# Two-layer graph transformer attention over an edge list with skip connections

A Trainium2 kernel in raw Bass, and a series of changes to it. Each change is traced through the code, then its result is given.

The kernel runs two attention layers, with 4 and 2 heads, over 3,125 nodes and 103,125 edges. `mask_and_projections` builds a mask from edge counts in `NBAT` batches, stores it through SP to `mask_scratch`, and meanwhile scales the first layer's weights and computes its K and V. `projections2` computes K and V of the second layer, and `attention` works through tiles of 125 rows in each layer. Every phase is a block of five engine queues, and explicit semaphores order all traffic between them. Class `Scales` derives scale factors from exponent bits and counts its scaled weights, bias row and bias columns on `s_scaled`.

## The inputs

The reference program's inputs, by name, type and shape:

~~~text
x: float32 [3125, 128]
src: int32 [103125]
dst: int32 [103125]
L0_gnn_Wq1: float32 [128, 512]
L0_gnn_bq1: float32 [512]
L0_gnn_Wk1: float32 [128, 512]
L0_gnn_bk1: float32 [512]
L0_gnn_Wv1: float32 [128, 512]
L0_gnn_bv1: float32 [512]
L0_gnn_Ws1: float32 [128, 512]
L0_gnn_bs1: float32 [512]
L0_gnn_Wq2: float32 [512, 256]
L0_gnn_bq2: float32 [256]
L0_gnn_Wk2: float32 [512, 256]
L0_gnn_bk2: float32 [256]
L0_gnn_Wv2: float32 [512, 256]
L0_gnn_bv2: float32 [256]
L0_gnn_Ws2: float32 [512, 128]
L0_gnn_bs2: float32 [128]
~~~

## The kernel

This version passes the check below. Parts that the changes do not touch are left out, as marked.

~~~python
import math
from contextlib import ExitStack
import concourse.bass as bass
import concourse.mybir as mybir
F32 = mybir.dt.float32
F16 = mybir.dt.float16
BF16 = mybir.dt.bfloat16
I32 = mybir.dt.int32
ALU = mybir.AluOpType
ACT = mybir.ActivationFunctionType
AX = mybir.AxisListType
N = 3125
TP = 125
NT = N // TP
C = 128
H1, H2 = 4, 2
E = 103125
CE = 125
NCH = E // CE
CG = 11
CP = NCH // CG
PT = 4
PW = PT * TP
PIECES = [(a, min(a + PW, N)) for a in range(0, N, PW)]
NP = len(PIECES)
JW = 4 * C
JPIECES = [(a, min(a + JW, N)) for a in range(0, N, JW)]
FB = 16
CUTS = ((0, 512), (512, 1024), (1024, 1536), (1536, 2048), (2048, 2432), (2432, 2816), (2816, N))
HALVES = ((0, 1), (2, 3))
ND = 4
NQ = len(CUTS) - ND
EXP_PARTS = ((0, 1), (2, 3), (4, 5, 6))
LEAD = 5
NORM_GROUPS = ((0, 12), (12, 23), (23, NT))
STORES_AT = {(14, 0): ((0, 6),), (14, 1): ((6, 12),), (24, 1): ((12, 18),), (NT, 0): ((18, 23), (23, NT))}
NORMS_AT = {(13, h, k): (6 * h + k - 1,) for h in range(2) for k in range(1, 7)}
NORMS_AT.update({(24, h, k): tuple(range(12 + 6 * h + k - 1, min(23, 12 + 6 * h + k))) for h in range(2) for k in range(1, 7)})
ROW_SPLIT = ((0, 112), (112, TP))
WD = 6
CB = 150
CA = -(-N // CB)
ROWS = WD * CA
WB = 6
KW = 2
PAIR = 2
BIG = 1.5 * 2.0 ** 23
NBAT = -(-N // (WD * WB))
WG = 5
NWP = WG * C
SLOTS = KW * C
PER_BANK = 512 // CB
BANKS_PER = WB // PER_BANK
PAIRS = 2
LARGEST_AFTER, LISTS_AFTER, BOUNDS_AT, SCALE_AFTER, ROOT_AT, KV_FROM, CHECK_AFTER = 1, 5, 4, 7, 8, 15, 17
LISTS_AT = (9, 10, 12, 13)
HOTS = 3
LOGS = 4
UNIT_BANKS = 3
SOON = 4
LOG_SPLIT = ((0, 112), (112, ROWS))
SLOW = 3
MID = 1600.0
FAR = 300.0
STEEP = 2.0 ** 100
NO_COUNT = 2.0 ** -60
SCALE = float(C) ** -0.5
TINY = 1e-30
NO_EDGE = 1e28
P_UP = 2.0 ** 14
LOG_P_UP = math.log(P_UP)
V_UP = 2.0 ** 12
EXPONENT = 0x7F800000
INVERSE = 254 << 23
EPS_DENOM = 1e-16
EPS_NORM = 1e-5
def wait(eng, sem, value):
    if not (isinstance(value, int) and value <= 0):
        eng.wait_ge(sem, value)
def blocks_in(cut):
    return range(cut[0] // C, -(-cut[1] // C))
def width_of(b):
    return min(C, N - b * C)
def build(nc, x, src, dst, Wq1, bq1, Wk1, bk1, Wv1, bv1, Ws1, bs1,
          Wq2, bq2, Wk2, bk2, Wv2, bv2, Ws2, bs2, out):
    mask_dram = nc.dram_tensor("mask_scratch", (NBAT * WB * WD, CA * CB), F32, kind="Internal").ap()
    hT_dram = nc.dram_tensor("hT_scratch", (C, H1, N), F32, kind="Internal").ap()
    with ExitStack() as ctx:
        def sb(name, shape, dt=F32):
            return ctx.enter_context(nc.sbuf_tensor(name, shape, dt))
        ident = sb("ident", [C, C])
        s_seen = ctx.enter_context(nc.semaphore("wait_seen"))
        h_max = sb("h_max", [C, H1, NT, 1])
        with ExitStack() as lay:
            def sb1(name, shape, dt=F32):
                return lay.enter_context(nc.sbuf_tensor(name, shape, dt))
# ... lines 97 to 111 left out
        with ExitStack() as lay:
            def sb2(name, shape, dt=F32):
                return lay.enter_context(nc.sbuf_tensor(name, shape, dt))
# ... lines 115 to 127 left out
class Scales:
    def __init__(self, nc, sb, sem, layer, H, KC, W, v_row, bias_cols, v_back, abs_w, up, bank, ident):
        self.nc, self.H, self.KC, self.W = nc, H, KC, W
        self.v_row, self.cols = v_row, bias_cols
        self.v_back, self.abs_w, self.bank, self.ident = v_back, abs_w, bank, ident
        self.top = sb(f"feature_max{layer}", [C, KC])
        self.top_b = sb(f"feature_max_b{layer}", [C, KC, C])
        self.abs_rows = sb(f"bias_rows{layer}", [C, 3, H * C])
        self.up = up
        names = ("abs_weights", "feature_bounds", "bounds_summed", "ratio", "root", "scales", "scale_columns", "scaled")
        (self.s_abs, self.s_top, self.s_bound, self.s_ratio, self.s_root, self.s_up, self.s_colp, self.s_scaled) = (
            sem(f"{n}_ready{layer}") for n in names)
    def magnitudes(self, act):
        for i in range(3):
            act.activation(self.abs_w[:, i, :, :], self.W[i][:, :, :], ACT.Abs).then_inc(self.s_abs, 1)
            act.activation(self.abs_rows[:, i, :], self.v_row[:, :] if i == 2 else self.abs_rows[:, i, :], ACT.Abs).then_inc(self.s_abs, 1)
    def root(self, act):
        act.wait_ge(self.s_ratio, 1)
        act.activation(self.up[:, 0, :], self.up[:, 0, :], ACT.Sqrt).then_inc(self.s_root, 1)
    def bounds(self, pe):
        pe.wait_ge(self.s_abs, 6)
# ... lines 149 to 152 left out
                                 start=k == 0, stop=k == self.KC - 1)
            last.then_inc(self.s_bound, 1)
    def columns(self, pe):
        pe.wait_ge(self.s_up, 1)
        for i in range(2):
            for h in range(self.H):
                n = i * self.H + h
                last = pe.matmul(self.bank[4][:, n:n + 1], self.up[0:1, i, h * C:(h + 1) * C], self.ident[0:1, 0:1],
                                 start=True, stop=True)
        last.then_inc(self.s_colp, 1)
    def largest(self, dve, link, features):
        link(dve.tensor_reduce(self.top[:, :], features, AX.XY, ALU.max, apply_absolute_value=True))
        dve.tensor_copy(self.top_b[:, :, :], self.top[:, :].unsqueeze(2).broadcast_to([C, self.KC, C])
                        ).then_inc(self.s_top, 1)
    def power(self, dve, link, to, of):
        link(dve.tensor_scalar(to.bitcast(I32), of.bitcast(I32), EXPONENT, None, ALU.bitwise_and))
    def inverse(self, dve, link, to, of, sem=None):
        link(dve.tensor_scalar(to.bitcast(I32), of.bitcast(I32), -1, INVERSE, ALU.mult, ALU.add), sem)
    def scale(self, dve, link):
        self.scale_bounds(dve, link)
        self.scale_weights(dve, link)
        self.multiply_weights(dve)
        self.scale_columns(dve, link)
    def scale_bounds(self, dve, link):
        up, bound, H = self.up, self.abs_rows, self.H
        for i in range(3):
            dve.wait_ge(self.s_bound, i + 1)
            ins = dve.scalar_tensor_tensor(bound[:, i, :], self.bank[i][:, 0:H * C], TINY, bound[:, i, :], ALU.max, ALU.add)
        link(ins)
        self.power(dve, link, up[:, 0, :], bound[:, 0, :])
        self.inverse(dve, link, up[:, 0, :], up[:, 0, :])
        dve.tensor_tensor(up[:, 0, :], bound[:, 1, :], up[:, 0, :], ALU.mult).then_inc(self.s_ratio, 1)
        self.power(dve, link, self.v_back[:, :], bound[:, 2, :])
        self.inverse(dve, link, up[:, 2, :], self.v_back[:, :])
        dve.tensor_scalar(self.v_back[:, :], self.v_back[:, :], 1.0 / (V_UP * P_UP), None, ALU.mult)
        link(dve.tensor_scalar(up[:, 2, :], up[:, 2, :], V_UP, None, ALU.mult))
    def scale_weights(self, dve, link):
        up, H = self.up, self.H
        dve.wait_ge(self.s_root, 1)
        self.power(dve, link, up[:, 0, :], up[:, 0, :])
        self.inverse(dve, link, up[:, 1, :], up[:, 0, :], self.s_up)
    def multiply_weights(self, eng):
        up, H = self.up, self.H
        eng.wait_ge(self.s_up, 1)
        for i in (0, 2, 1):
            w = self.W[i]
            factor = up[:, i, :].unsqueeze(1).broadcast_to([C, self.KC, H * C])
            eng.tensor_tensor(w[:, :, :], w[:, :, :], factor, ALU.mult).then_inc(self.s_scaled, 1)
        eng.tensor_tensor(self.v_row[:, :], self.v_row[:, :], up[:, 2, :], ALU.mult).then_inc(self.s_scaled, 1)
    def scale_columns(self, dve, link):
        H = self.H
        dve.wait_ge(self.s_colp, 1)
        self.wait_rows(dve)
        for i in range(2):
            b = self.cols[i]
            dve.tensor_tensor(b[:, :], b[:, :], self.bank[4][:, i * H:(i + 1) * H], ALU.mult).then_inc(self.s_scaled, 1)
        self.wait_scaled(dve)
    def wait_weights(self, eng):
        eng.wait_ge(self.s_scaled, 2)
    def wait_rows(self, eng):
        eng.wait_ge(self.s_scaled, 4)
    def wait_scaled(self, eng):
        eng.wait_ge(self.s_scaled, 6)
def mask_and_projections(nc, x, src, dst, Wk, bk, Wv, bv, Wq, bq, Ws, bs,
                         ident, L, mask_dram):
    xT, KT, V = L["featT"], L["KT"], L["V"]
    with ExitStack() as ctx:
        def sb(name, shape, dt=F32):
            return ctx.enter_context(nc.sbuf_tensor(name, shape, dt))
        def sem(name):
            return ctx.enter_context(nc.semaphore(name))
        Wk_sb, Wv_sb = sb("Wk1_sb", [C, 1, H1 * C]), sb("Wv1_sb", [C, 1, H1 * C])
        bk_sb, bv_sb = sb("bk1_sb", [C, H1]), sb("bv1_sb", [C, H1 * C])
        abs_w = sb("abs_w1", [C, 3, 1, H1 * C])
        k_room = L["K_room"][:, :].bitcast(F32)
        xres = k_room[0:TP, 0:NT * C].rearrange("p (t c) -> p t c", c=C)
        up_at = (H1 - 1) * N
        up = k_room[:, up_at:up_at + 3 * H1 * C].rearrange("c (i n) -> c i n", i=3)
        minus = sb("minus_ident", [C, C], F16)
        hot = sb("hot", [C, HOTS, PAIR * WB * KW * (ROWS + CB)], BF16)
        rel = sb("rel", [C, 2, NWP * KW, 2], F16)
        row_iota, col_iota = sb("row_iota", [C, ROWS], F16), sb("col_iota", [C, CB], F16)
        log = sb("log", [ROWS, LOGS, WB * CB])
        zeros = sb("zeros", [1, 512], BF16)
        pick = sb("pick", [96, C], BF16)
# ... lines 238 to 240 left out
        bias_high = [k_room[0:96, bias_at + (2 + i) * 256:bias_at + (3 + i) * 256].bitcast(BF16) for i in range(2, 4)]
        tiny = sb("tiny", [ROWS, 1])
        last_i, last = sb("last_i", [CP, CG], I32), sb("last", [CP, CG])
        first_dst = sb("first_dst", [CP, NWP], F16)
# ... lines 245 to 249 left out
        def late(t0, n, dt):
            return V[:, t0:t0 + n, :, :, :].rearrange("p t h a c -> p (t h a c)").bitcast(dt)
        below = V[0:CP, 0:7, :, :, :].rearrange("p t h a c -> p (t h a c)").bitcast(BF16)[:, 0:CG * NWP
                                                                   ].rearrange("p (g w) -> p g w", g=CG)
        got = [late(10, 3, I32)[:, 0:WG * SLOTS], late(13, 3, I32)[:, 0:WG * SLOTS]]
        digit = late(16, 3, F32)[:, 0:WG * SLOTS]
        row_v, col_v = late(19, 3, F32)[:, 0:WG * SLOTS], late(22, 3, F32)[:, 0:WG * SLOTS]
        probe = late(7, 2, I32)[:, 0:WG * CE]
# ... lines 258 to 267 left out
        SH = WB * ROWS + CB
        slow_rows = [hot_flat[:, i * SH:i * SH + WB * ROWS] for i in range(2 * SLOW)]
        slow_cols = [hot_flat[:, i * SH + WB * ROWS:(i + 1) * SH] for i in range(2 * SLOW)]
        banks = ctx.enter_context(nc.psum_tensor("mask_banks", [C, 8, 512], F32))
# ... lines 272 to 296 left out
        XG = 4
        x_groups = [range(a, min(a + XG, NT)) for a in range(0, NT, XG)]
        EG = 6
        e_groups = [(w, g, min(g + EG, CG)) for w in range(2) for g in range(0, CG, EG)]
        EB, LIST_BANKS, CHUNK_BANK = (5, 6), (7, 4), 4
        LOG_STORED = 16 * len(LOG_SPLIT)
        HALF = PAIR * WB * KW * ROWS
        CONSTS = 9
        KU = H1 * NP
        UNITS = KU + NT
        def window_values(kind, n):
            return rel[:, kind, n * C * KW:(n + 1) * C * KW, :].rearrange("e (w k) two -> e w k two", k=KW)
# ... lines 309 to 328 left out
        LAST_AT = NBAT - 2
# ... lines 330 to 339 left out
        with nc.Block() as block:
            @block.sync
            def _(sp):
                with nc.allow_non_contiguous_dma("the last destination of each chunk"):
                    sp.dma_start(last_i[:, :], dst.rearrange("(p g e) -> p g e", p=CP, g=CG)[:, :, CE - 1:CE]
                                 .rearrange("p g one -> p (g one)")).then_inc(s_last, 16)
                for r0, r1 in ROW_SPLIT:
                    sp.dma_start(xres[r0:r1, :, :], x.rearrange("(t p) c -> p t c", p=TP)[r0:r1, :, :]).then_inc(s_x, 16)
                for ends in s_got:
                    sp.wait_ge(ends[0], 16)
                sp.dma_start(Wk_sb[:, 0, :], Wk).then_inc(s_wk, 16)
                sp.dma_start(L["Wq"][:, 0, :], Wq).then_inc(s_wk, 16)
                sp.dma_start(Wv_sb[:, 0, :], Wv).then_inc(s_wk, 16)
                for i, b in enumerate((bk, bq)):
                    sp.dma_start(scales.abs_rows[:, i, :], b.partition_broadcast(C)).then_inc(s_rows, 16)
                sp.dma_start(bv_sb[:, :], bv.partition_broadcast(C)).then_inc(s_rows, 16)
                with nc.allow_non_contiguous_dma("small bias columns"):
                    sp.dma_start(bk_sb[:, :], bk.rearrange("(h c) -> c h", c=C)).then_inc(s_bias, 16)
                    sp.dma_start(L["bq"][:, :], bq.rearrange("(h c) -> c h", c=C)).then_inc(s_bias, 16)
                sp.dma_start(L["bs"][:, :], bs.partition_broadcast(TP)).then_inc(s_late, 16)
                sp.dma_start(L["Ws"][:, 0, :], Ws).then_inc(s_late, 16)
                blocks = mask_dram.rearrange("(w j) (a b) -> (j a) w b", j=WD, b=CB)
                for b in range(NBAT):
                    sp.wait_ge(s_log, PAIRS + b + 1)
                    for r0, r1 in LOG_SPLIT:
                        sp.dma_start(blocks[r0:r1, WB * b:WB * (b + 1), :],
                                     log[r0:r1, b % LOGS, :].rearrange("p (w b) -> p w b", b=CB)
                                     ).then_inc(s_stored[b % LOGS], 16)
                for i in range(LOGS):
                    sp.wait_ge(s_stored[i], LOG_STORED * len(range(i, NBAT, LOGS)))
            @block.scalar
            def _(act):
# ... lines 372 to 379 left out
                def unit(m, part):
                    psum, *to = unit_parts(m)
                    act.wait_ge((s_up, s_lowp)[part], m + 1)
                    kind, t = order[m]
                    if kind == "V" and part == 0:
                        act.wait_ge(s_pad, 1)
                    if kind == "K":
                        h = t // NP
                        if h == H1 - 1:
                            act.wait_ge(s_parts, 6)
                        ins = act.activation(to[part], psum, ACT.Identity, bias=bk_sb[:, h:h + 1])
                    else:
# ... lines 392 to 402 left out
                for b in range(NBAT):
# ... lines 404 to 407 left out
                    if b == KV_FROM:
                        scales.wait_scaled(act)
                    logarithm(b)
                    if b in unit_of:
# ... lines 412 to 437 left out
            def _(pool):
# ... lines 439 to 448 left out
                pool.memset(tiny[:, :], NO_COUNT).then_inc(s_const, 1)
                pool.iota(row_iota[:, :], [[1, ROWS]], base=0, channel_multiplier=0,
                          allow_small_or_imprecise_dtypes=True).then_inc(s_const, 1)
                pool.iota(col_iota[:, :], [[1, CB]], base=0, channel_multiplier=0,
                          allow_small_or_imprecise_dtypes=True).then_inc(s_const, 1)
                pool.wait_ge(s_chunk, 1)
                def load_probe(n):
                    pool.indirect_dma_start(probe[:, n * CE:(n + 1) * CE], None, dst.rearrange("(c e) -> c e", e=CE),
                                            bass.IndirectOffsetOnAxis(ap=chunk_i[:, n:n + 1], axis=0)).then_inc(s_probe[n], 16)
                def load_slots(n):
                    for which, ends in enumerate((dst, src)):
                        pool.indirect_dma_start(got[which][:, n * SLOTS:(n + 1) * SLOTS], None,
                                                ends.rearrange("(e one) -> e one", one=1),
                                                bass.IndirectOffsetOnAxis(ap=start_i[:, n:n + 1], axis=0)
                                                ).then_inc(s_got[which][n], 16)
                load_probe(0)
                pool.wait_ge(s_chunk, 2)
                load_probe(1)
                pool.wait_ge(s_start, 1)
                load_slots(0)
                for n in range(2, WG):
                    load_probe(n)
                pool.wait_ge(s_start, 2)
                for n in range(1, WG):
                    load_slots(n)
                pool.wait_ge(s_ident, 1)
                pool.tensor_scalar(minus[:, :], ident[:, :], -1.0, None, ALU.mult).then_inc(s_minus, 1)
                pool.wait_ge(scales.s_bound, 3)
                pool.iota(batch_iota, [[1, WB * ROWS]], base=0, channel_multiplier=0,
                          allow_small_or_imprecise_dtypes=True).then_inc(s_const, 1)
                pool.iota(base, [[-WB * ROWS, NBAT]], base=0, channel_multiplier=0,
                          allow_small_or_imprecise_dtypes=True).then_inc(s_const, 1)
                pool.memset(pick[:, :], 0.0).then_inc(s_part, 1)
                pool.wait_ge(s_part, 1)
                for i in range(3):
                    pool.memset(pick[32 * i:32 * i + 1, :], 1.0).then_inc(s_parts, 1)
                pool.wait_ge(s_parts, 3)
                scales.multiply_weights(pool)
                scales.wait_rows(pool)
                pool.wait_ge(s_parts, 3)
                bias = bv_sb[0:96, :]
                pool.tensor_copy(bias_high[0], bias).then_inc(s_part, 1)
                pool.wait_ge(s_part, 2)
                pool.tensor_copy(bias_parts[0:32, :], bias_high[0][0:32, :]).then_inc(s_parts, 1)
                pool.tensor_tensor(bias_left, bias, bias_high[0], ALU.subtract).then_inc(s_part, 1)
                pool.wait_ge(s_part, 3)
                pool.tensor_copy(bias_high[1], bias_left).then_inc(s_part, 1)
                pool.wait_ge(s_part, 4)
                pool.tensor_copy(bias_parts[32:64, :], bias_high[1][32:64, :]).then_inc(s_parts, 1)
                pool.tensor_tensor(bias_parts[64:96, :], bias_left[64:96, :], bias_high[1][64:96, :], ALU.subtract).then_inc(s_parts, 1)
                pool.wait_ge(s_parts, 6)
                pool.wait_ge(s_list, 4)
                pool.tensor_scalar(valid, row_v, float(ROWS), None, ALU.is_lt).then_inc(s_part, 1)
                pool.tensor_scalar(digit, row_v, 0.0, None, ALU.is_ge).then_inc(s_part, 1)
                pool.wait_ge(s_part, 6)
                pool.tensor_tensor(valid, valid, digit, ALU.mult).then_inc(s_part, 1)
            @block.vector
            def _(dve):
                chain = [0]
                def link(ins, sem=None):
                    chain[0] += sem is None
                    ins.then_inc(sem or s_dve, 1)
                    dve.wait_ge(sem or s_dve, chain[0] if sem is None else 1)
                dve.memset(zeros[:, :], 0.0).then_inc(s_log, PAIRS)
                dve.memset(many[:, :], 0).then_inc(s_glog, PAIRS)
                dve.wait_ge(s_last, 16)
                link(dve.tensor_scalar(last[:, :], last_i[:, :], -MID, None, ALU.add))
                dve.wait_ge(s_const, 3)
                def chunks_below(w0, w1, g0, g1):
                    for g in range(g0, g1):
                        dve.tensor_scalar(below[:, g, w0 * C:w1 * C], first_dst[:, w0 * C:w1 * C], last[:, g:g + 1], None,
                                          ALU.is_gt).then_inc(s_below, 1)
                def first_chunks(w0, w1):
                    dve.wait_ge(s_chunkp, w1)
                    link(dve.tensor_scalar(chunk_f[:, w0:w1], chunks_psum(w0)[:, w0:w1], float(NCH - 1), None, ALU.min))
                    dve.tensor_copy(chunk_i[:, w0:w1], chunk_f[:, w0:w1]).then_inc(s_chunk, 1)
                chunks_below(0, 1, 0, CG)
# ... lines 526 to 529 left out
                def first_slots(g0, g1):
                    for n in range(g0, g1):
                        dve.wait_ge(s_probe[n], 16)
                    G = g1 - g0
                    e0, e1 = g0 * CE, g1 * CE
                    link(dve.tensor_tensor(lower[:, e0:e1].rearrange("p (n e) -> p n e", n=G),
                                           probe[:, e0:e1].rearrange("p (n e) -> p n e", n=G),
                                           window_dst[:, g0:g1].unsqueeze(2).broadcast_to([C, G, CE]), ALU.is_lt))
                    link(dve.tensor_reduce(skip[:, g0:g1], lower[:, e0:e1].rearrange("p (n e) -> p n e", n=G), AX.X, ALU.add))
                    link(dve.scalar_tensor_tensor(skip[:, g0:g1], chunk_f[:, g0:g1], float(CE), skip[:, g0:g1], ALU.mult, ALU.add))
                    dve.tensor_scalar(start_i[:, g0:g1], skip[:, g0:g1], float(E - SLOTS), None, ALU.min).then_inc(s_start, 1)
                def slot_values(g0, g1):
                    for n in range(g0, g1):
                        for which in range(2):
                            dve.wait_ge(s_got[which][n], 16)
                    G = g1 - g0
                    a, b = g0 * SLOTS, g1 * SLOTS
                    link(dve.tensor_scalar(digit[:, a:b], got[1][:, a:b], 1.0 / CB, 0.5 / CB - 0.5, ALU.mult, ALU.add))
                    link(dve.tensor_scalar(digit[:, a:b], digit[:, a:b], BIG, BIG, ALU.add, ALU.subtract))
                    row3, dst3 = (v[:, a:b].rearrange("p (n e) -> p n e", n=G) for v in (row_v, got[0]))
                    link(dve.tensor_tensor(row3, dst3, window_dst[:, g0:g1].unsqueeze(2).broadcast_to([C, G, SLOTS]), ALU.subtract))
                    dve.scalar_tensor_tensor(row_v[:, a:b], row_v[:, a:b], float(CA), digit[:, a:b], ALU.mult, ALU.add).then_inc(s_list, 1)
                    dve.scalar_tensor_tensor(col_v[:, a:b], digit[:, a:b], -float(CB), got[1][:, a:b], ALU.mult, ALU.add).then_inc(s_list, 1)
                def row_values(n):
                    dve.wait_ge(s_lp, n + 1)
                    dve.tensor_scalar(window_values(0, n), psum_values(0), -FAR, FAR, ALU.max, ALU.min).then_inc(s_rel[0], 1)
                def hots(d):
# ... lines 557 to 560 left out
                    n = len(windows) * KW
                    for kind, (iota, width) in enumerate(((row_iota, ROWS), (col_iota, CB))):
                        values = rel[:, kind, windows[0] * KW:windows[0] * KW + n, :]
                        dve.tensor_tensor(
# ... lines 565 to 570 left out
                dve.wait_ge(s_const, 7)
                for b in range(NBAT):
                    if b % PAIR == 0:
                        hots(b // PAIR)
                    if b == 0:
                        first_slots(1, WG)
                    if b == LARGEST_AFTER:
                        dve.wait_ge(s_xt, len(x_groups))
                        scales.largest(dve, link, xT[:, :, :].rearrange("c k (t n) -> c k t n", n=TP))
                    if b == LISTS_AFTER:
                        slot_values(1, WG)
                    if b - 1 in LISTS_AT:
                        row_values(LISTS_AT.index(b - 1) + 1)
                    if b == SCALE_AFTER:
                        dve.wait_ge(s_bias, 32)
                        scales.scale_bounds(dve, link)
                    if b == ROOT_AT + 1:
                        scales.scale_weights(dve, link)
                    if b == ROOT_AT + 5:
                        scales.scale_columns(dve, link)
                    if b == CHECK_AFTER:
                        dve.wait_ge(s_part, 7)
                        dve.tensor_reduce(inside[:, :], valid, AX.X, ALU.add).then_inc(s_in, 1)
                    if b == CHECK_AFTER + 4:
                        dve.wait_ge(s_inp, 1)
                        dve.tensor_scalar(many[:, :], bank[CHUNK_BANK][0:1, 511:512], float(E), None, ALU.is_lt).then_inc(s_many, 1)
                        dve.memset(V[:, NT - 1, :, :, :], 0.0).then_inc(s_pad, 1)
                def ends_on_partitions(which):
                    for n, (of, g0, g1) in enumerate(e_groups):
                        if of == which:
                            dve.wait_ge(s_ep, n + 1)
                            to = (row_of, col_of)[which].rearrange("e (p g) -> e g p", g=CG)[:, g0:g1, :]
                            dve.tensor_copy(to, bank[EB[n % 2]][0:CE, 0:(g1 - g0) * CP].rearrange("e (g p) -> e g p", p=CP)
                                            ).then_inc(s_e, 1)
                dve.wait_ge(s_many, 1)
                is_many = dve.value_load(many[0:1, 0:1], min_val=0, max_val=1)
                with dve.If(is_many > 0):
                    dve.wait_ge(s_ends, 32)
                    dve.wait_ge(s_cnt, NBAT)
                    dve.wait_ge(s_const, CONSTS)
                    link(dve.tensor_scalar(high, ends_i[:, 1, :], 1.0 / CB, 0.5 / CB - 0.5, ALU.mult, ALU.add))
                    link(dve.tensor_scalar(high, high, BIG, BIG, ALU.add, ALU.subtract))
                    dve.scalar_tensor_tensor(ends_f[:, 0, :], ends_i[:, 0, :], float(CA), high, ALU.mult, ALU.add
                                             ).then_inc(s_ends_list, 1)
                    dve.scalar_tensor_tensor(ends_f[:, 1, :], high, -float(CB), ends_i[:, 1, :], ALU.mult, ALU.add
                                             ).then_inc(s_ends_list, 1)
                    for which in range(2):
                        ends_on_partitions(which)
                    dve.wait_ge(s_e, len(e_groups))
                    def general_hots(b, c, u):
                        for i in range(SLOW):
# ... lines 622 to 624 left out
                            ins = dve.tensor_scalar(slow_cols[u * SLOW + i], col_iota[0:CE, :], col_of[:, bass.ds(chunk, 1)],
                                                    None, ALU.is_equal)
                        ins.then_inc(s_ghot, 1)
                    with dve.Fori(0, NBAT) as b:
# ... lines 629 to 635 left out
            def _(pe):
# ... lines 637 to 643 left out
                def list_transposes(n):
                    pe.wait_ge(s_list, 2 if n == 0 else 4)
                    for i in range(2):
                        wait(pe, s_rel[i], n)
                    if n > 0:
                        pe.wait_ge(scales.s_ratio, 1)
                    for i, values in enumerate((row_v, col_v)):
                        for k in range(KW):
# ... lines 652 to 654 left out
                def unit(m):
# ... lines 656 to 662 left out
                    else:
                        r = width_of(t)
                        pe.wait_ge(s_parts, 6)
                        pe.matmul(psum[0:r, :], xT[:, 0, t * C:t * C + r], Wv_sb[:, 0, :], start=True, stop=False,
                                  skip_group_check=True)
                        ins = pe.matmul(psum[0:r, :], pick[:, 0:r], bias_parts[:, :], start=False, stop=True,
                                        skip_group_check=True)
                    ins.then_inc(s_up, 1)
                def unit_low(m):
                    psum, hi, _ = unit_parts(m)
# ... lines 673 to 686 left out
                for b in range(NBAT):
# ... lines 688 to 707 left out
                    if b == KV_FROM:
                        scales.wait_weights(pe)
                        for kind in range(2):
                            pe.wait_ge(s_rel[kind], WG)
# ... lines 712 to 718 left out
                with pe.If(is_many > 0):
# ... lines 720 to 729 left out
                    def general_batch(b, u):
# ... lines 731 to 733 left out
                        CS = NCH // SLOW
# ... lines 735 to 754 left out
def projections2(nc, x, bs2, xres, Wk, bk, Wv, bv, Wq, bq, Ws, L, hT_dram, h_max, ident):
    hT, KT, V = L["featT"], L["KT"], L["V"]
    with ExitStack() as ctx:
        def sb(name, shape, dt=F32):
            return ctx.enter_context(nc.sbuf_tensor(name, shape, dt))
        def sem(name):
            return ctx.enter_context(nc.semaphore(name))
# ... lines 762 to 766 left out
        bank = [ctx.enter_context(nc.psum_tensor(f"proj_bank{i}", [C, 512], F32)) for i in range(5)]
# ... lines 768 to 777 left out
        with nc.Block() as block:
            @block.sync
            def _(sp):
                sp.dma_start(Wk_sb[:, :, :], Wk.rearrange("(k c) n -> c k n", c=C)).then_inc(s_w, 16)
                sp.dma_start(L["Wq"][:, :, :], Wq.rearrange("(k c) n -> c k n", c=C)).then_inc(s_w, 16)
                sp.dma_start(Wv_sb[:, :, :], Wv.rearrange("(k c) n -> c k n", c=C)).then_inc(s_w, 16)
                for i, b in enumerate((bk, bq)):
                    sp.dma_start(scales.abs_rows[:, i, :], b.partition_broadcast(C)).then_inc(s_rows, 16)
                sp.dma_start(bv_sb[:, :], bv.partition_broadcast(C)).then_inc(s_rows, 16)
                for p, (a, b) in enumerate(JPIECES):
                    sp.dma_start(hT[:, :, a:b], hT_dram[:, :, a:b]).then_inc(s_h[p], 16)
                for r0, r1 in ROW_SPLIT:
                    sp.dma_start(xres[r0:r1, :, :], x.rearrange("(t p) c -> p t c", p=TP)[r0:r1, :, :]).then_inc(s_x, 16)
                sp.dma_start(bs_sb[:, :], bs2.partition_broadcast(TP)).then_inc(s_x, 16)
            @block.scalar
            def _(act):
                with nc.allow_non_contiguous_dma("small bias columns"):
                    act.dma_start(bk_sb[:, :], bk.rearrange("(h c) -> c h", c=C)).then_inc(s_bias, 16)
                    act.dma_start(L["bq"][:, :], bq.rearrange("(h c) -> c h", c=C)).then_inc(s_bias, 16)
                act.dma_start(L["Ws"][:, :, :], Ws.rearrange("(k c) n -> c k n", c=C)).then_inc(s_late, 16)
                act.wait_ge(s_w, 48)
                act.wait_ge(s_rows, 48)
                scales.magnitudes(act)
                scales.root(act)
                scales.wait_scaled(act)
                for n in range(H2 * NP):
                    h, (a, b) = n % H2, JPIECES[n // H2]
                    act.wait_ge(s_kp, n + 1)
                    wait(act, s_klo, n - 1)
                    for to in (k_now[:, n % 2, 0:b - a], KT[:, h, 0, a:b]):
                        act.activation(to, bank[n % 2][:, 0:b - a], ACT.Identity, bias=bk_sb[:, h:h + 1]).then_inc(s_k, 1)
                act.wait_ge(s_late, 16)
            @block.gpsimd
            def _(pool):
                for t in range(NT):
                    pool.wait_ge(s_v, t + 1)
                    r = width_of(t)
                    pool.tensor_copy(V[0:r, t, :, 0, :], v_now[0:r, t % 2, :, :]).then_inc(s_vhi, 1)
                pool.wait_ge(s_x, 16 * len(ROW_SPLIT) + 16)
                pool.tensor_tensor(xres[:, :, :], xres[:, :, :],
                                   bs_sb[:, :].unsqueeze(1).broadcast_to([TP, NT, C]), ALU.add).then_inc(s_added, 1)
                pool.wait_ge(s_added, 1)
            @block.vector
            def _(dve):
                chain = [0]
                def link(ins, sem=None):
                    chain[0] += sem is None
                    ins.then_inc(sem or s_dve, 1)
                    dve.wait_ge(sem or s_dve, chain[0] if sem is None else 1)
                link(dve.memset(V[:, NT - 1, :, :, :], 0.0))
                scales.largest(dve, link, h_max[:, :, :, :])
                dve.wait_ge(s_bias, 32)
                scales.scale(dve, link)
                def value_low(t):
                    dve.wait_ge(s_vhi, t + 1)
                    r = width_of(t)
                    dve.tensor_tensor(V[0:r, t, :, 1, :], v_now[0:r, t % 2, :, :], V[0:r, t, :, 0, :],
                                      ALU.subtract).then_inc(s_vlo, 1)
                n = 0
                for p, (a, b) in enumerate(JPIECES):
                    for h in range(H2):
                        dve.wait_ge(s_k, 2 * n + 2)
                        dve.tensor_tensor(KT[:, h, 1, a:b], k_now[:, n % 2, 0:b - a], KT[:, h, 0, a:b],
                                          ALU.subtract).then_inc(s_klo, 1)
                        n += 1
                    for t in blocks_in((a, b)):
                        r = width_of(t)
                        dve.wait_ge(s_vp, t + 1)
                        wait(dve, s_vlo, t - 1)
                        dve.tensor_tensor(v_now[0:r, t % 2, :, :].rearrange("p h c -> p (h c)"),
                                          bank[2 + t % 2][0:r, 0:H2 * C], bv_sb[0:r, :], ALU.add).then_inc(s_v, 1)
                        if t > 0:
                            value_low(t - 1)
                value_low(NT - 1)
            @block.tensor
            def _(pe):
                scales.bounds(pe)
                scales.columns(pe)
                scales.wait_weights(pe)
                n = 0
                for p, (a, b) in enumerate(JPIECES):
                    pe.wait_ge(s_h[p], 16)
                    for h in range(H2):
                        wait(pe, s_k, 2 * (n - 1))
                        for k in range(H1):
                            last = pe.matmul(bank[n % 2][:, 0:b - a], Wk_sb[:, k, h * C:(h + 1) * C],
                                             hT[:, k, a:b], start=k == 0, stop=k == H1 - 1)
                        last.then_inc(s_kp, 1)
                        n += 1
                    for t in blocks_in((a, b)):
                        r = width_of(t)
                        wait(pe, s_v, t - 1)
                        for k in range(H1):
                            last = pe.matmul(bank[2 + t % 2][0:r, 0:H2 * C], hT[:, k, t * C:t * C + r], Wv_sb[:, k, :],
                                             start=k == 0, stop=k == H1 - 1)
                        last.then_inc(s_vp, 1)
def attention(nc, layer, H, KC, L, mask_dram, ident, s_seen, done=(), hT_dram=None, h_max=None, xres=None, y=None, stats=None, out=None):
    featT, KT, V, v_back, Wq, Ws, bq = (L[n] for n in ("featT", "KT", "V", "v_back", "Wq", "Ws", "bq"))
    W = H * C if layer == 1 else C
    with ExitStack() as ctx:
        def sb(name, shape, dt=F32):
            return ctx.enter_context(nc.sbuf_tensor(f"{name}_l{layer}", shape, dt))
        def bank(name):
            return ctx.enter_context(nc.psum_tensor(f"{name}_l{layer}", [C, 512], F32))
        def sem(name):
            return ctx.enter_context(nc.semaphore(f"{name}_l{layer}"))
        q_now = sb("q_now", [C, 2, TP])
        QT = sb("QT", [C, 2, 2, C], F16)
# ... lines 886 to 902 left out
        S = [bank(f"score{i}") for i in range(3)]
        T = [bank(f"transposed{i}") for i in range(2)]
# ... lines 905 to 926 left out
        EP = len(EXP_PARTS)
        FIRST = ((0, CUTS[1][1]), (CUTS[1][1], N))
        s_first = [sem("mask_first_a"), sem("mask_first_b")]
        PART_PIECES = ((0, 1), (2, 3), (4, 5), (6,)) if layer == 1 else ((0, 1, 2, 3), (4, 5, 6))
        MASK_PARTS = [(CUTS[pieces[0]][0], CUTS[pieces[-1]][1]) for pieces in PART_PIECES]
        CLEAR_AT = ({(0, 2): 0, (0, 5): 1, (1, 2): 2, (1, 5): 3, (2, 1): 4, (2, 4): 5, (2, 6): 6} if layer == 1 else
                    {(1, 1): 0, (1, 3): 1, (1, 4): 2, (1, 6): 3, (0, 1): 4, (0, 3): 5, (0, 5): 6})
        CLEAR_AHEAD = {p: 2 if layer == 2 and p in PART_PIECES[0] else 1 for p in range(NP)}
# ... lines 935 to 957 left out
        with nc.Block() as block:
# ... lines 959 to 1019 left out
            def _(pool):
                def query_parts(n, u):
                    pool.wait_ge(s_qs, n + 1).then_inc(s_seen, 1)
                    pool.tensor_copy(QT[:, u, 0, 0:TP], q_now[:, u, :]).then_inc(s_qh, 1)
                    pool.wait_ge(s_qh, n + 1)
                    pool.tensor_tensor(QT[:, u, 1, 0:TP], q_now[:, u, :], QT[:, u, 0, 0:TP], ALU.subtract).then_inc(s_q, 1)
                def low_parts(s, h):
                    for p in range(ND):
                        a, b = CUTS[p]
                        half = half_of(p)
                        if p == HALVES[half][0]:
                            pool.wait_ge(s_fhi, len(HALVES) * s + half + 1)
                            wait(pool, s_flip[half][1], 16 * s)
                        pool.tensor_tensor(parts[0:TP, 1, a:b], prob[:, h % 2, a:b], parts[0:TP, 0, a:b],
                                           ALU.subtract).then_inc(s_flo, 1)
                def finish(t, h):
                    s = t * H + h
                    o = summed[:, h % 2, :]
                    pool.wait_ge(s_sum, s + 1)
                    pool.tensor_tensor(o, o, v_back[0:TP, h * C:(h + 1) * C], ALU.mult).then_inc(s_back, 1)
                    pool.wait_ge(s_w2, s + 1)
                    pool.wait_ge(s_back, s + 1).then_inc(s_seen, 1)
                    pool.tensor_scalar(o, o, weight[:, h % 2:h % 2 + 1], None, ALU.mult).then_inc(s_wtd, 1)
                    pool.wait_ge(s_skip, t + 1)
                    pool.wait_ge(s_wtd, s + 1)
                    if layer == 1:
                        if h == 0:
                            wait(pool, s_rp, t)
                        pool.tensor_tensor(rows[:, h * C:(h + 1) * C], o, skip[:, h * C:(h + 1) * C],
                                           ALU.add).then_inc(s_out, 1)
                    elif h == 0:
                        pool.tensor_tensor(rows[:, :], o, skip[:, :], ALU.add).then_inc(s_out, 1)
                    else:
                        pool.wait_ge(s_out, s)
                        pool.tensor_tensor(y[:, bass.ds(t, 1), :].rearrange("p a c -> p (a c)"), o, rows[:, :],
                                           ALU.add).then_inc(s_out, 1)
                def tile(t, i, parity):
                    wait(pool, s_sp, t)
                    pool.tensor_copy(feat_now[:, :, :], featT[:, :, bass.ds(t * TP, TP)]).then_inc(s_feat, 1)
                    for h in range(H):
                        s = t * H + h
                        if h > 0:
                            finish(t, h - 1)
                        elif not is_first(t):
                            finish(t - 1, H - 1)
                        if exists(ahead(t, h, 3)[0]):
                            query_parts(s + 3, (h + 3) % 2)
                        tn, hn = ahead(t, h, 1)
                        if exists(tn):
                            low_parts(s + 1, hn)
                for n in range(3):
                    query_parts(n, n % 2)
                low_parts(0, 0)
                over_tiles(tile)
                finish(NT - 1, H - 1)
# ... lines 1075 to 1142 left out
            def _(dve):
                def clear_mask(t, p):
# ... lines 1145 to 1150 left out
                    piece = mask[:, t % 2, a:b]
                    dve.scalar_tensor_tensor(piece, piece, STEEP, piece, ALU.mult, ALU.min).then_inc(s_cleared, 1)
                def masked_scores(s, h, p, parity):
                    a, b = CUTS[p]
# ... lines 1155 to 1164 left out
                    if p == NP - 1:
# ... lines 1166 to 1168 left out
                        wait(dve, s_w2, s - 1)
                        dve.tensor_scalar(neg_max[:, h % 2:h % 2 + 1], neg_top[:, :], LOG_P_UP, None, ALU.add).then_inc(s_max, 1)
                def low_part(s, h, q):
                    n = len(blocks_in(CUTS[ND + q]))
# ... lines 1173 to 1175 left out
                def weights(s, h, k):
# ... lines 1177 to 1179 left out
                    if k == 2:
                        dve.wait_ge(s_steps, 3 * s + 1)
                        dve.tensor_scalar(denom[:, :], all_total[:, :], (1.0 if layer == 1 else float(H2)) / P_UP,
                                          EPS_DENOM, ALU.mult, ALU.add).then_inc(s_steps, 1)
                    if k == 3:
                        dve.wait_ge(s_steps, 3 * s + 2)
                        dve.reciprocal(inv[:, :], denom[:, :]).then_inc(s_steps, 1)
                    if k == 4:
                        dve.wait_ge(s_steps, 3 * s + 3)
                        wait(dve, s_wtd, s - 1)
                        dve.tensor_scalar(weight[:, h % 2:h % 2 + 1], neg_max[:, h % 2:h % 2 + 1], NO_EDGE, inv[:, 0:1],
                                          ALU.is_lt, ALU.mult).then_inc(s_w2, 1)
                def value_sum(s, h):
                    dve.wait_ge(s_fv, ND * (s + 1))
# ... lines 1194 to 1212 left out
                def normed_rows(t):
                    g = next(n for n, (a, b) in enumerate(NORM_GROUPS) if a <= t < b)
                    dve.wait_ge(s_inv, g + 1)
                    dve.tensor_scalar(y[:, t, :], y[:, t, :], moments[:, t, 0:1], dev[:, t:t + 1],
                                      ALU.subtract, ALU.mult).then_inc(s_normed, 1)
                def tile(t, i, parity):
                    for h in range(H):
# ... lines 1220 to 1370 left out
_INS = ["x", "src", "dst"] + ["L0_gnn_" + a + b + n for n in "12" for a, b in
                              (("W", "q"), ("b", "q"), ("W", "k"), ("b", "k"), ("W", "v"), ("b", "v"), ("W", "s"), ("b", "s"))]
def kernel(**inputs):
# ... lines 1374 to 1379 left out
    for name in _INS:
        a = _np.ascontiguousarray(inputs[name])
        arrays[f"in_{name}"] = a
        args.append(nc.dram_tensor(f"in_{name}", a.shape, _mybir.dt.from_np(a.dtype), kind="ExternalInput").ap())
    args.append(nc.dram_tensor("out", (N, C), F32, kind="ExternalOutput").ap())
# ... lines 1385 to 1388 left out
~~~

## The check

Each version is built for the chip and then run in the instruction-level simulator with its race detector on. The run must end, and the outputs must be finite and agree with the reference within bounds. A version can fail by a data race (a PSUM bank conflict among them), a semaphore race, a deadlock, NaN or inf, wrong values, a read of memory that it has not written, or a refusal by the build. The simulator fills memory that was never written with NaN and refuses most reads of bytes that still belong to an earlier tile.

## Change 1, to the kernel above

~~~diff
--- before.py
+++ after.py
@@ -202,7 +202,6 @@
     def scale_columns(self, dve, link):
         H = self.H
         dve.wait_ge(self.s_colp, 1)
-        self.wait_rows(dve)
         for i in range(2):
             b = self.cols[i]
             dve.tensor_tensor(b[:, :], b[:, :], self.bank[4][:, i * H:(i + 1) * H], ALU.mult).then_inc(self.s_scaled, 1)
@@ -496,7 +495,6 @@
                 pool.wait_ge(s_part, 4)
                 pool.tensor_copy(bias_parts[32:64, :], bias_high[1][32:64, :]).then_inc(s_parts, 1)
                 pool.tensor_tensor(bias_parts[64:96, :], bias_left[64:96, :], bias_high[1][64:96, :], ALU.subtract).then_inc(s_parts, 1)
-                pool.wait_ge(s_parts, 6)
                 pool.wait_ge(s_list, 4)
                 pool.tensor_scalar(valid, row_v, float(ROWS), None, ALU.is_lt).then_inc(s_part, 1)
                 pool.tensor_scalar(digit, row_v, 0.0, None, ALU.is_ge).then_inc(s_part, 1)
~~~

The change removes the `wait_rows` call from `scale_columns` and the Pool queue's `s_parts` wait for 6 ahead of its `s_list` wait. Two things are to be checked: whether every `s_scaled` count waited on in `wait_weights` and `wait_rows` still implies that the awaited `multiply_weights` products are finished, and whether the Pool writes of `valid` and `digit` are ordered after every access they conflict with.

In the first layer Pool issues the four products of `multiply_weights`, which add 4 to `s_scaled`, and the Vector queue's `scale_columns` adds 2. `dve.wait_ge(self.s_colp, 1)` leads back through PE's `columns` to `s_up` and to no product. A count of 2 or 4 can now include the column increments, so `wait_weights` and `wait_rows` lose their meaning. That needs batch `ROOT_AT + 5` = 13 to overtake products released by `s_up` in batch 9.

On Pool, the last wait on Pool's own work ahead of the first `valid` write is now `pool.wait_ge(s_part, 4)`; `s_list` counts Vector writes. After it, `pool.tensor_copy(bias_parts[32:64, :], bias_high[1][32:64, :])` gives partitions 32–47 to core 0, since cores count from the first partition. `pool.tensor_scalar(valid, row_v, float(ROWS), None, ALU.is_lt)` spans 128 partitions, so core 2 reads 32–47. The Trainium skill (GPSIMD Engine Reference) says that a core starts the next instruction without waiting for the others. Two cores can read one block of 16 partitions at once, a hazard independent of the batch timing above.

Verdict: it fails with a data race.

Result: the version failed with a data race.

~~~text
RaceCondition: Serialization hazard (Pool instruction with Q7 core 0 reading SBUF partitions 32-47 then Pool instruction with Q7 core 2 reading SBUF partitions 32-47): the earlier instruction is Pool instruction #45 and engine Pool is only synchronized with Pool instructions through #44 when the current instruction issues; two Q7 cores both reading, or both writing, the same 16 SBUF partitions at the same time can corrupt data and hang the Pool engine (seen on trn2 hardware). Make the Pool engine wait for the earlier instruction's completion before it issues the current one.
Earlier instruction:
I-1047 :  PL TensorCopy wait:S[bias_part_chain]>=4 out=[dt.bfloat16@bias_parts_set+16384:[[512, 32], [1, 512]]] in=[dt.bfloat16@KT1_set+824382:[[25000, 32], [1, 512]]]  update:S[bias_parts_ready]++1
Current instruction:
[cut]
~~~

## Change 2, to the kernel above

~~~diff
--- before.py
+++ after.py
@@ -482,7 +482,6 @@
                 pool.wait_ge(s_part, 1)
                 for i in range(3):
                     pool.memset(pick[32 * i:32 * i + 1, :], 1.0).then_inc(s_parts, 1)
-                pool.wait_ge(s_parts, 3)
                 scales.multiply_weights(pool)
                 scales.wait_rows(pool)
                 pool.wait_ge(s_parts, 3)
@@ -496,7 +495,6 @@
                 pool.wait_ge(s_part, 4)
                 pool.tensor_copy(bias_parts[32:64, :], bias_high[1][32:64, :]).then_inc(s_parts, 1)
                 pool.tensor_tensor(bias_parts[64:96, :], bias_left[64:96, :], bias_high[1][64:96, :], ALU.subtract).then_inc(s_parts, 1)
-                pool.wait_ge(s_parts, 6)
                 pool.wait_ge(s_list, 4)
                 pool.tensor_scalar(valid, row_v, float(ROWS), None, ALU.is_lt).then_inc(s_part, 1)
                 pool.tensor_scalar(digit, row_v, 0.0, None, ALU.is_ge).then_inc(s_part, 1)
~~~

The change removes two Pool waits on `s_parts`, the one for 3 just before `multiply_weights` and the one for 6 just before the `s_list` wait. Two things are to be checked: whether the `pick` memsets are complete before anything that relies on them proceeds, and whether the Pool instructions after the `bias_parts` writes need no result that the wait for 6 guaranteed.

`s_parts` receives 3 from the `pick` memsets and 3 from the `bias_parts` writes, so PE's `pe.wait_ge(s_parts, 6)` still covers `pick`. On Pool itself, `pool.wait_ge(s_part, 1)` stands before the three memsets, and the next wait is `eng.wait_ge(self.s_up, 1)`. The Vector queue raises `s_up` in `scale_weights`, behind `s_root`, which counts no memset.

The memset with `i` = 1 writes partition 32. Pool's cores take an instruction's partitions in blocks of 16 from its first one, so core 0 writes in block 32–47. The first product of `multiply_weights` writes all 128 partitions, and there core 2 writes 32–47. Core 2 has no share in the memset and may start while core 0 is still writing. Two cores then write the same block with no wait between them.

The missing wait for 6 leaves a second pair: the `bias_parts[32:64, :]` copy on core 0 and the 128-partition `valid` instruction on core 2. It stands behind `scales.wait_rows(pool)` on the same queue, so the memset pair is met first.

Verdict: it fails with a data race.

Result: the version failed with a data race.

~~~text
RaceCondition: Serialization hazard (Pool instruction with Q7 core 0 writing SBUF partitions 32-47 then Pool instruction with Q7 core 2 writing SBUF partitions 32-47): the earlier instruction is Pool instruction #35 and engine Pool is only synchronized with Pool instructions through #33 when the current instruction issues; two Q7 cores both reading, or both writing, the same 16 SBUF partitions at the same time can corrupt data and hang the Pool engine (seen on trn2 hardware). Make the Pool engine wait for the earlier instruction's completion before it issues the current one.
Earlier instruction:
I-1030 :  PL Memset out=[dt.bfloat16@pick_set+4096:[[128, 1], [1, 128]]] mode=Const constant=16256  update:S[bias_parts_ready]++1
Current instruction:
[cut]
~~~

## Change 3, to the kernel above

~~~diff
--- before.py
+++ after.py
@@ -496,12 +496,6 @@
                 pool.wait_ge(s_part, 4)
                 pool.tensor_copy(bias_parts[32:64, :], bias_high[1][32:64, :]).then_inc(s_parts, 1)
                 pool.tensor_tensor(bias_parts[64:96, :], bias_left[64:96, :], bias_high[1][64:96, :], ALU.subtract).then_inc(s_parts, 1)
-                pool.wait_ge(s_parts, 6)
-                pool.wait_ge(s_list, 4)
-                pool.tensor_scalar(valid, row_v, float(ROWS), None, ALU.is_lt).then_inc(s_part, 1)
-                pool.tensor_scalar(digit, row_v, 0.0, None, ALU.is_ge).then_inc(s_part, 1)
-                pool.wait_ge(s_part, 6)
-                pool.tensor_tensor(valid, valid, digit, ALU.mult).then_inc(s_part, 1)
             @block.vector
             def _(dve):
                 chain = [0]
@@ -589,7 +583,8 @@
                     if b == ROOT_AT + 5:
                         scales.scale_columns(dve, link)
                     if b == CHECK_AFTER:
-                        dve.wait_ge(s_part, 7)
+                        link(dve.tensor_scalar(valid, row_v, float(ROWS), None, ALU.is_lt))
+                        link(dve.scalar_tensor_tensor(valid, row_v, 0.0, valid, ALU.is_ge, ALU.mult))
                         dve.tensor_reduce(inside[:, :], valid, AX.X, ALU.add).then_inc(s_in, 1)
                     if b == CHECK_AFTER + 4:
                         dve.wait_ge(s_inp, 1)
~~~

The change moves the computation of `valid` from the Pool queue to the Vector queue at `CHECK_AFTER`, using two linked instructions without `digit`. Two things are to be checked: whether `row_v` still holds the values of `slot_values`, with those writes ordered before the new reads, and whether every `valid` write is complete before the `tensor_reduce` into `inside` and conflicts with no other access.

`slot_values(1, WG)` writes `row_v` on the Vector queue at `b` = 5, and the new reads stand on that queue at `b` = 17. The Trainium skill (VectorE: DVE Perf Modes) says that a semaphore or one intervening op makes such a read safe; `scale_bounds` at 7 and `scale_weights` at 9 supply many, with `link` waits. `row_v` occupies tiles 19 to 21 of `V`, and ACT's V units take `act.wait_ge(s_pad, 1)`, which is raised at `b` = 21. The values are intact and ordered.

The three Pool instructions on `valid` and `digit` are deleted. `link` makes the Vector queue wait on `s_dve` after the `is_lt` write and again after the `is_ge`-times-`valid` write, so `tensor_reduce` reads the finished product. `s_part` now ends at 4, the largest count Pool still waits for. The dropped `pool.wait_ge(s_parts, 6)` guarded only deleted instructions: the `bias_parts[64:96, :]` write now ends Pool's queue, and it shares no partitions with the `[32:64]` copy before it.

Verdict: it passes the check.

Result: the version passed the check.

## Change 4, to the kernel above

~~~diff
--- before.py
+++ after.py
@@ -589,7 +589,8 @@
                     if b == ROOT_AT + 5:
                         scales.scale_columns(dve, link)
                     if b == CHECK_AFTER:
-                        dve.wait_ge(s_part, 7)
+                        link(dve.tensor_scalar(valid, row_v, float(ROWS), None, ALU.is_lt))
+                        link(dve.scalar_tensor_tensor(valid, row_v, 0.0, valid, ALU.is_ge, ALU.mult))
                         dve.tensor_reduce(inside[:, :], valid, AX.X, ALU.add).then_inc(s_in, 1)
                     if b == CHECK_AFTER + 4:
                         dve.wait_ge(s_inp, 1)
~~~

The change replaces the Vector queue's `s_part` wait for 7 with two linked instructions that compute `valid` from `row_v`, leaving the Pool queue's own computation in place. Two things are to be checked: whether the `row_v` writes of `slot_values` are ordered before the Vector reads, and whether the Pool accesses to `valid` are ordered against the Vector accesses to it.

`slot_values` writes `row_v` on the Vector queue, finally at `b` = 5, and the links of `scale_bounds` and `scale_weights` lie between those writes and the reads at `b` = 17. Pool reads `row_v` too, behind `pool.wait_ge(s_list, 4)`, and two engines' reads of the same SBUF bytes do not conflict. That place holds.

Pool still writes `valid`, then `digit`, then the product into `valid`, raising `s_part` to 5, 6 and 7. The diff takes away the Vector queue's wait on that semaphore. The last earlier Vector wait shown that covers Pool work is `wait_scaled` at `b` = 13, whose 6 are Pool's four products and two column writes; six bias instructions stand on Pool between those products and `valid`. `link` counts `s_dve` alone. The Vector `is_lt` write and the Pool `is_lt` write therefore hit the same bytes unordered, and a late Pool write can undo the Vector product.

`s_pad` also no longer follows Pool's read of `digit` in tiles 16 to 18 of `V`. It is raised at `b` = 21, so the clash at 17 comes first.

Verdict: it fails with a data race.

Result: the version failed with a data race.

~~~text
RaceCondition: Single-core race (core 0)
WRITE(V1) without proper synchronization with prior op WRITE(V1) which is Pool instruction #47, but this WRITE is only synchronized with Pool instructions through #40.
Prior Instruction I-1051 :  PL TensorScalarPtr wait:S[edge_values_ready]>=4 out=[dt.float32@V1_set+1536:[[12800, 128], [1, 1280]]] in=[dt.float32@V1_set+9728:[[12800, 128], [1, 1280]], 126] op0=AluOpType.is_lt reverse0=False op1=AluOpType.bypass reverse1=False apply_transpose=False is_tensor_scalar_addr=False is_scalar_tensor_tensor=False is_tensor_tensor_scan=False negate_second_output=False  update:S[bias_part_chain]++1
[cut]
~~~

## Change 5, on top of change 3

~~~diff
--- before.py
+++ after.py
@@ -171,7 +171,6 @@
     def scale(self, dve, link):
         self.scale_bounds(dve, link)
         self.scale_weights(dve, link)
-        self.multiply_weights(dve)
         self.scale_columns(dve, link)
     def scale_bounds(self, dve, link):
         up, bound, H = self.up, self.abs_rows, self.H
@@ -191,14 +190,11 @@
         dve.wait_ge(self.s_root, 1)
         self.power(dve, link, up[:, 0, :], up[:, 0, :])
         self.inverse(dve, link, up[:, 1, :], up[:, 0, :], self.s_up)
-    def multiply_weights(self, eng):
-        up, H = self.up, self.H
-        eng.wait_ge(self.s_up, 1)
         for i in (0, 2, 1):
             w = self.W[i]
             factor = up[:, i, :].unsqueeze(1).broadcast_to([C, self.KC, H * C])
-            eng.tensor_tensor(w[:, :, :], w[:, :, :], factor, ALU.mult).then_inc(self.s_scaled, 1)
-        eng.tensor_tensor(self.v_row[:, :], self.v_row[:, :], up[:, 2, :], ALU.mult).then_inc(self.s_scaled, 1)
+            dve.tensor_tensor(w[:, :, :], w[:, :, :], factor, ALU.mult).then_inc(self.s_scaled, 1)
+        dve.tensor_tensor(self.v_row[:, :], self.v_row[:, :], up[:, 2, :], ALU.mult).then_inc(self.s_scaled, 1)
     def scale_columns(self, dve, link):
         H = self.H
         dve.wait_ge(self.s_colp, 1)
@@ -482,8 +478,6 @@
                 pool.wait_ge(s_part, 1)
                 for i in range(3):
                     pool.memset(pick[32 * i:32 * i + 1, :], 1.0).then_inc(s_parts, 1)
-                pool.wait_ge(s_parts, 3)
-                scales.multiply_weights(pool)
                 scales.wait_rows(pool)
                 pool.wait_ge(s_parts, 3)
                 bias = bv_sb[0:96, :]
~~~

The change moves the weight and `v_row` multiplications from `multiply_weights` into `scale_weights` on the Vector queue for both layers, and drops the Pool call with the `s_parts` wait before it. Two things are to be checked: whether `up`, `W` and `v_row` are final and free when the Vector multiplications access them, and whether Pool reads `bv_sb` only after its scaled value is complete.

Row 2 of `up` is linked at the end of `scale_bounds`; `power` links row 0, and `inverse` links row 1 on `s_up`, so the Vector queue has itself waited for `s_up`. ACT's `magnitudes` reads every `W` and `v_row` for 6 increments of `s_abs`; `bounds` on PE begins with `pe.wait_ge(self.s_abs, 6)`, and `scale_bounds` takes `s_bound` up to 3. Those reads are over before the products write. PE's `columns` reads `up` and does not write it. ACT writes head `H1 - 1` of K over `up` after `act.wait_ge(s_parts, 6)`, a count that Pool completes behind `wait_rows`. The first place holds in both layers.

The Vector queue raises `s_scaled` for `W[0]`, `W[2]`, `W[1]` and `v_row`, counts 1 to 4, and `self.wait_rows(dve)` keeps the columns at 5 and 6. Pool's remaining `scales.wait_rows(pool)` needs 4, so `bv_sb` is scaled when it is read. The `pool.wait_ge(s_parts, 3)` after it still separates the memsets from the `bias_high[0]` copy.

Verdict: it passes the check.

Result: the version passed the check.

## Change 6, to the kernel above

~~~diff
--- before.py
+++ after.py
@@ -589,7 +589,7 @@
                     if b == ROOT_AT + 5:
                         scales.scale_columns(dve, link)
                     if b == CHECK_AFTER:
-                        dve.wait_ge(s_part, 7)
+                        dve.wait_ge(s_part, 6)
                         dve.tensor_reduce(inside[:, :], valid, AX.X, ALU.add).then_inc(s_in, 1)
                     if b == CHECK_AFTER + 4:
                         dve.wait_ge(s_inp, 1)
~~~

The change lowers the Vector queue's wait on `s_part` at `CHECK_AFTER` from 7 to 6. Two things are to be checked: whether the count of 6 implies that the last Pool write of `valid` is complete before the `tensor_reduce` into `inside` reads it, and whether the Pool reads of `valid` and `digit` are complete before their bytes are reused after `s_pad`.

Pool raises `s_part` seven times: the full `pick` memset, the `bias_high[0]` copy, `bias_left`, the `bias_high[1]` copy, then the `is_lt` write of `valid` as fifth, the `is_ge` write of `digit` as sixth, and `pool.tensor_tensor(valid, valid, digit, ALU.mult)` as seventh. Pool holds that last instruction behind `pool.wait_ge(s_part, 6)`. The Vector queue now waits for the same 6 before `dve.tensor_reduce(inside[:, :], valid, AX.X, ALU.add)`.

When the sixth increment lands, both are released. Pool writes `valid` in place while the Vector engine reads it, and neither waits for the other. A read ahead of the write sums the bare `is_lt` flags, so slots with a negative `row_v` are counted as inside. This is a read and a write of `valid` with no order.

`s_pad` follows the reduction at `b` = 21, so it no longer implies that Pool has read `digit`, tiles 16 to 18 of `V`, before ACT's V units. That fault lies four batches behind the clash on `valid`.

Verdict: it fails with a data race.

Result: the version failed with a data race.

~~~text
RaceCondition: Single-core race (core 0)
WRITE(V1) without proper synchronization with prior op READ(V1) which is DVE instruction #87, but this WRITE is only synchronized with DVE instructions through #72.
Prior Instruction I-1226 : DVE TensorReduce wait:S[bias_part_chain]>=6 out=[dt.float32@inside_set:[[1, 128], [1, 1]]] in=[dt.float32@V1_set+1536:[[12800, 128], [1, 1280]]] op=AluOpType.add axis=AxisListType.X  update:S[inside_ready]++1
Current Instruction I-1054 :  PL TensorTensor wait:S[bias_part_chain]>=6 out=[dt.float32@V1_set+1536:[[12800, 128], [1, 1280]]] in=[dt.float32@V1_set+1536:[[12800, 128], [1, 1280]], dt.float32@V1_set+8192:[[12800, 128], [1, 1280]]] op=AluOpType.mult  update:S[bias_part_chain]++1
~~~

## Change 7, on top of change 5

~~~diff
--- before.py
+++ after.py
@@ -198,7 +198,6 @@
     def scale_columns(self, dve, link):
         H = self.H
         dve.wait_ge(self.s_colp, 1)
-        self.wait_rows(dve)
         for i in range(2):
             b = self.cols[i]
             dve.tensor_tensor(b[:, :], b[:, :], self.bank[4][:, i * H:(i + 1) * H], ALU.mult).then_inc(self.s_scaled, 1)
~~~

The change removes the `wait_rows` call from `scale_columns`, so the bias columns are scaled after the `s_colp` wait alone. Two things are to be checked: whether the `cols` and `bank[4]` operands are ready and free without that wait, and whether `s_scaled` counts of 2 and 4 still imply that the multiplications awaited by `wait_weights` and `wait_rows` are complete.

`cols` holds the two bias columns, loaded by two DMAs of 16 each, and the Vector queue takes `dve.wait_ge(s_bias, 32)` before scaling in both layers. ACT uses `bk_sb` as its `bias` only after `wait_scaled`, a count of 6. `bank[4]` is filled by `columns`, which attaches `s_colp` to its last matmul; matmuls complete in program order, so `dve.wait_ge(self.s_colp, 1)` covers all `2 * H` columns. In the version it starts from, `wait_rows` counted Vector products into `w` and `v_row` alone, none of them an operand here. The operands are ready and free.

All six increments of `s_scaled` now come from one queue: `scale_weights` issues `W[0]`, `W[2]`, `W[1]` and `v_row`, and `scale_columns` issues the two columns after them. The Trainium skill (PSUM — Partial Sum Buffer) states that VectorE's queue is strict FIFO. The columns are increments 5 and 6, so 2 still means the K and V weights, 4 still includes `v_row`, and 6 means everything.

Verdict: it passes the check.

Result: the version passed the check.
